# A change to a kernel

A Trainium2 kernel in raw Bass. Each change is traced through the code before it is run; then its result is given, and at the end why.

## The inputs

From the reference program:

~~~python
kernel_name = 'mk_adaln_d1_jaxref_r8_065c93'
~~~

The reference program's inputs, by name, type and shape:

~~~text
L0_attn_hidden_states: float32 [4, 1024, 128]
L0_attn_q_a: float32 [16, 128, 64]
L0_attn_q_b: float32 [16, 64, 8]
L0_attn_k_a: float32 [16, 128, 64]
L0_attn_k_b: float32 [16, 64, 8]
L0_attn_v_w: float32 [128, 128]
L0_attn_v_b: float32 [128]
L0_attn_o_w: float32 [128, 128]
L0_attn_o_b: float32 [128]
L0_ffn_gate_w: float32 [128, 8]
L0_ffn_bias: float32 [8]
L0_ffn_up_w: float32 [8, 128, 512]
L0_ffn_up_b: float32 [8, 512]
L0_ffn_down_w: float32 [8, 512, 128]
L0_ffn_down_b: float32 [8, 128]
L0_ffn_sw_up: float32 [128, 512]
L0_ffn_sb_up: float32 [512]
L0_ffn_sw_down: float32 [512, 128]
L0_ffn_sb_down: float32 [128]
L0_c: float32 [4, 128]
L0_wmod: float32 [128, 768]
~~~

## The kernel

This version passes the check below. Parts that the changes do not touch are left out, as marked.

~~~python
import concourse.bass as bass
from concourse import mybir
# ... lines 3 to 8 stand in the diff
B, T, D, H, R = 4, 1024, 128, 16, 64
HD = D // H
P = 128
TT = T // P
NT = B * TT
CH = 512
NC = B * T // CH
HG = 4
NG = H // HG
# ... lines 18 to 23 stand in the diff
KB = KA + 3
SCALE = float(HD) ** -0.5
# ... lines 26 to 39 left out
NR = len(ROWS)
# ... lines 41 to 44 left out
LEAD = 12
XR = 3
PR = 4
# ... lines 48 to 50 left out
    row_at = NR + LEAD
# ... lines 52 to 119 left out
XBANK = exp_banks()
SLOT_BYTES = 18 * 16
PART_BYTES = 3 * 16
PV_FREE = PR
# ... lines 124 to 129 stand in the diff
            return ctx.enter_context(nc.sbuf_tensor(name, shape, dt))
        def sem(name):
            return ctx.enter_context(nc.semaphore(name))
# ... lines 133 to 140 stand in the diff
        hT = sb("hT", [P, 2, CH])
        qf = sb("qf", [P, 2, CH])
        rest = sb("rest", [P, 2, CH])
        parts = sb("parts", [P, 2, 3, CH], BF16)
        o_sb = sb("o_sb", [P, 2, CH])
# ... lines 146 to 155 left out
        ident = sb("ident", [P, P])
# ... lines 157 to 159 left out
        ones16 = sb("ones16", [16, T], BF16)
        wq = sb("wq", [P, D])
        wk = sb("wk", [P, D])
        wv = sb("wv", [P, D])
        wo = sb("wo", [P, D])
# ... lines 165 to 170 left out
        wm = sb("wm", [P, 6 * D])
        modT = sb("modT", [P, 6, B])
        modc = sb("modc", [P, 2])
        gates = sb("gates", [P, 2, B, D])
        gw = sb("gw", [P, E])
        gb_sb = sb("gb_sb", [1, E])
        ub = sb("ub", [P, NE, IT])
        db_sb = sb("db_sb", [NE, D])
        score = sb("score", [P, NT, E])
        below = sb("below", [P, E, E])
        rank = sb("rank", [P, NT, E])
        wsum = sb("wsum", [P, NT])
        wts = sb("wts", [P, NT, NE])
        st2 = sb("st2", [P, NT, 6])
# ... lines 185 to 190 stand in the diff
        qaT_sb = probs[:, 0:1024].rearrange("p (n d) -> p n d", n=8)
        kaT_sb = probs[:, 1024:2048].rearrange("p (n d) -> p n d", n=8)
        qbd = probs[:, 2048:2176].rearrange("p (n d) -> p n d", n=8)
# ... lines 194 to 211 stand in the diff
        waited_pool = sem("waited_pool")
        waited_dve = sem("waited_dve")
# ... lines 214 to 225 left out
        silu_done = sem("silu_done")
# ... lines 227 to 234 stand in the diff
        var_done = sem("var_done")
# ... lines 236 to 242 left out
        vg_done = sem("vg_done")
# ... lines 244 to 248 left out
        exp_done = sem("exp_done")
        tri_done = sem("tri_done")
        pv_done = sem("pv_done")
        out_copied = sem("out_copied")
        rden_done = sem("rden_done")
        ffn_loaded = sem("ffn_loaded")
        bias_loaded = sem("bias_loaded")
# ... lines 256 to 263 left out
        h2_filled = sem("h2_filled")
# ... lines 265 to 267 left out
        route_step = sem("route_step")
        wts_done = sem("wts_done")
        wt_filled = sem("wt_filled")
# ... lines 271 to 280 stand in the diff
        block = ctx.enter_context(nc.Block())
        xt = x.rearrange("(n p) d -> p n d", p=P)
        ot = out.rearrange("(n p) d -> p n d", p=P)
        def batches(eng, body):
# ... lines 285 to 290 stand in the diff
            return NU * (NG * b + q) + PV_FREE
        def exps(b, q, u):
            return NX * (NG * b + q) + sum(COLS_PER_UNIT[:u + 1]) + XR
        @block.sync
        def _(sp):
# ... lines 296 to 304 left out
            sp.dma_start(ob_sb[:, :], o_b).then_inc(small_loaded, 16)
            sp.dma_start(gw[:, :], gate_w).then_inc(small_loaded, 16)
            sp.dma_start(gb_sb[:, :], gate_b).then_inc(small_loaded, 16)
            sp.dma_start(x_sb[:, TT:NT, :], xt[:, TT:NT, :]).then_inc(x_rest, 16)
            sp.dma_start(ub[:, 0:E, :], up_b).then_inc(bias_loaded, 16)
# ... lines 310 to 315 stand in the diff
                    dst = parts_dram[bass.ds(b, 1), side, part, :, :, CH * c:CH * c + CH]
                    sp.dma_start(dst.rearrange("b h d t -> (b h d) t"), parts[:, side, part, :])\
# ... lines 318 to 340 left out
            def body(b, last):
                for s in PLAN[last]:
# ... lines 343 to 351 left out
                    if not last and s == ("exp", 1, 8, 0):
                        for side in range(2):
                            sp.wait_ge(parts_stored[side], 2 * PART_BYTES * (b + 2))
                        sp.wait_ge(exp_filled, NX * (NG * b + 1))
                        load_slot(b + 1, 0)
                if not last:
                    sp.wait_ge(exp_filled, NX * NG * (b + 1))
                    load_slot(b + 1, NG - 1)
# ... lines 360 to 370 stand in the diff
                    sp.dma_start(ot[:, bass.ds(TT * b + 4 * cc, 4), :], fin[:, cc, :, :]).then_inc(stored, 16)
            sp.wait_ge(stored, 16 * (NC + 1))
        @block.gpsimd
        def _(pool):
            pool.memset(ident[:, :], 0.0).then_inc(consts_zeroed, 1)
            pool.memset(identb[:, :], 0.0).then_inc(consts_zeroed, 1)
# ... lines 377 to 379 left out
            pool.memset(vg[:, :, :, :, :], 0.0).then_inc(consts_zeroed, 1)
            pool.wait_ge(consts_zeroed, 6)
            for m in (ident, identb):
                pool.affine_select(out=m[:, :], in_=m[:, :], compare_op=ALU.not_equal, fill=1.0, base=0,
                                   pattern=[[-1, P]], channel_multiplier=1).then_inc(consts_made, 1)
            pool.affine_select(out=maskb[:, :], in_=maskb[:, :], compare_op=ALU.is_ge, fill=NEG, base=0,
                               pattern=[[-1, P]], channel_multiplier=1).then_inc(consts_made, 1)
# ... lines 387 to 392 stand in the diff
                pool.tensor_tensor(rstd[:, c, :], rstd[:, c, :], mhalf[:, 0:4], ALU.pow).then_inc(rstd_done, 1)
# ... lines 394 to 437 left out
            def body(b, last):
                for s in PLAN[last]:
                    if s[0] == "exp":
# ... lines 441 to 444 left out
                        if u in DIAG and k == COLS_PER_UNIT[u] - 1:
                            pool.wait_ge(exp_done, exps(b, q, u))
                            pool.sem_inc(waited_pool, 1)
                            pool.affine_select(out=pr4[:, u % PR, :, 0:P], in_=pr4[:, u % PR, :, 0:P],
                                               compare_op=ALU.is_ge, fill=0.0, base=0,
                                               pattern=[[0, HG], [1, P]], channel_multiplier=-1)\
# ... lines 451 to 459 left out
                if not last:
                    pool.wait_ge(turn_free, turn(b, last, ("prep", "v", 1)) + 1)
                    pool.wait_ge(pv_done, units(b, NG - 1))
                    group_v(b + 1, 0)
# ... lines 464 to 469 stand in the diff
            act.dma_start(kaT_sb, kaT).then_inc(lowrank_loaded, 16)
# ... lines 471 to 526 left out
            for c in range(NC):
                b = c // 2
                act.wait_ge(h2_filled, c + 1)
                act.activation(h2T[:, CH * c:CH * c + CH], ps[4 + c % 2][:, :], ACT.Identity,
                               bias=modT[:, 3, b:b + 1], scale=modT[:, 4, b:b + 1]).then_inc(h2_done, 1)
# ... lines 532 to 551 stand in the diff
            pe.wait_ge(lowrank_loaded, 16 * 6)
            for side, (a, bd) in enumerate(((qaT_sb, qbd), (kaT_sb, kbd))):
                for n in range(8):
                    m = mm(ps[0][:, D * side + 16 * n:D * side + 16 * n + 16], a[:, n, :], bd[:, n, :],
                           start=True, stop=True)
            m.then_inc(qk_folded, 1)
# ... lines 558 to 566 stand in the diff
            pe.wait_ge(ones_made, 2)
            pe.wait_ge(ones_stored, 48)
            def prep(b, c, what, t):
# ... lines 570 to 572 left out
                if what == "norm":
                    pe.wait_ge(norm_done, m + 1)
                    for n in range(4):
                        last = tr(turn_bank[:, P * n:P * n + P], xn[:, c, n, :], ident[:, :])
# ... lines 577 to 674 left out
            for c in range(NC):
# ... lines 676 to 678 left out
                for n in range(4):
                    m = tr(ps[4 + c % 2][:, P * n:P * n + P], xn2[:, 4 * c + n, :], ident[:, :])
                m.then_inc(h2_filled, 1)
            for n in range(NT):
                pe.wait_ge(h2_done, n // 4 + 1)
# ... lines 684 to 691 stand in the diff
                for n in range(4):
                    m = tr(ps[c % 2][0:NE, P * n:P * n + P], wts[:, 4 * c + n, :], ident[:, :])
                m.then_inc(wt_filled, 1)
                if c >= 2:
                    pe.wait_ge(acc_started, c - 1)
                pe.wait_ge(wt_copied, c + 1)
                for n in range(4):
                    m = mm(ps[2 + c % 2][:, P * n:P * n + P], wT[:, c % 2, P * n:P * n + P], db_sb[:, :],
# ... lines 700 to 723 stand in the diff
            dve.memset(ones16[:, :], 1.0).then_inc(ones_made, 1)
            dve.memset(ones[:, :], 1.0).then_inc(ones_made, 1)
            def stat(b, c):
                m = 2 * b + c
                for t in range(4):
                    ins = dve.bn_stats(stats[:, c, t, :], x_sb[:, bass.ds(TT * b + 4 * c + t, 1), :].rearrange(
# ... lines 730 to 733 left out
                for t in range(4):
                    ins = dve.bn_aggr(mv[:, c, t, :], stats[:, c, t, :])
# ... lines 736 to 760 left out
            dve.tensor_copy(wq[:, :], ps[0][:, 0:D]).then_inc(qk_copied, 1)
            dve.tensor_copy(wk[:, :], ps[0][:, D:2 * D]).then_inc(qk_copied, 1)
            dve.wait_ge(mod_filled, 1)
            dve.tensor_copy(modT[:, :, :], ps[1][:, 0:6 * B].rearrange("p (j b) -> p j b", j=6)).then_inc(mod_step, 1)
            dve.wait_ge(mod_step, 1)
# ... lines 766 to 771 stand in the diff
                dve.tensor_scalar(sign_flat[:, j], ps[2 + j][:, :], 0.0, 2.0, ALU.is_ge, ALU.mult).then_inc(mod_step, 1)
            dve.wait_ge(mod_step, 4)
            for j in range(2):
                dve.scalar_tensor_tensor(out=gate_flat[:, j], in0=sign_flat[:, j], scalar=-1.0, in1=ps[2 + j][:, :],
                                         op0=ALU.add, op1=ALU.mult).then_inc(mod_step, 1)
# ... lines 777 to 779 left out
            dve.scalar_tensor_tensor(out=gate_flat[:, :], in0=sign_flat[:, :], scalar=-1.0, in1=gate_flat[:, :],
                                     op0=ALU.add, op1=ALU.mult).then_inc(mod_step, 1)
# ... lines 782 to 790 stand in the diff
                i, c0, w, h0, nh = ROWS[f]
                n = NR * (NG * b + q) + f
                dve.wait_ge(row_filled, n + 1)
                dve.tensor_reduce(rowmax[:, q % 2, h0:h0 + nh, i, c0 // CH], row_bank[f % 2][:, 0:w * nh].rearrange(
                    "p (h s) -> p h s", h=nh), AX.X, ALU.max).then_inc(row_free, 1)
# ... lines 796 to 861 left out
            dve.tensor_tensor(equal, equal, below[:, :, :].unsqueeze(1).broadcast_to([P, NT, E, E]), ALU.mult)\
                .then_inc(route_step, 1)
            dve.wait_ge(route_step, 5)
            dve.tensor_tensor(larger, larger, equal, ALU.add).then_inc(route_step, 1)
# ... lines 866 to 925 stand in the diff
# ... lines 926 to 931 left out
    arrays = dict(
# ... lines 933 to 937 left out
        sw_up=a["ffn_sw_up"], sb_up=a["ffn_sb_up"].reshape(IT, P).T, sw_down=a["ffn_sw_down"],
# ... lines 939 to 947 left out
~~~

## The check

Each version is built for the chip and then run in the instruction-level simulator with its race detector on. The run must end, and the outputs must be finite and agree with the reference within bounds. A version can fail by a data race, a semaphore race, a deadlock, NaN or inf, wrong values, a read of memory that it has not written, or a refusal by the build. The simulator fills memory that was never written with NaN and refuses most reads of bytes that still belong to an earlier tile.

## Change 1, to the kernel above

~~~diff
--- before.py
+++ after.py
@@ -3,6 +3,8 @@
 from contextlib import ExitStack
 F32 = mybir.dt.float32
 BF16 = mybir.dt.bfloat16
+U32 = mybir.dt.uint32
+I32 = mybir.dt.int32
 ALU = mybir.AluOpType
 ACT = mybir.ActivationFunctionType
 AX = mybir.AxisListType
@@ -18,6 +20,14 @@
 E, I = 8, 512
 NE = E + 1
 IT = I // P
+F32_ROW = D + 2
+W_COL, DEST_COL = D, D + 1
+SLOTS = 256
+ST = SLOTS // P
+MOST = B * T // SLOTS
+NS = 2 * MOST + E - 1
+NOWHERE = 1 << 20
+SCHUNK = 4
 EPS = 1e-5
 NEG = -1.0e30
 KA = 9 * HD
@@ -124,6 +134,8 @@
 def adaln_block(nc, x, qaT, kaT, qb, kb, vwT, owT, v_b, o_b, cT, wmod, gate_w, gate_b,
                 up_w, up_b, down_w, down_b, sw_up, sb_up, sw_down, sb_down, out):
     parts_dram = nc.dram_tensor("qk_parts", [B, 2, 3, H, HD, T], BF16).ap()
+    routed_dram = nc.dram_tensor("routed_rows", [NS * SLOTS, F32_ROW], F32).ap()
+    result_dram = nc.dram_tensor("routed_results", [2 * B * T, D], F32).ap()
     ctx = ExitStack()
     with ctx:
         def sb(name, shape, dt=F32):
@@ -133,8 +145,7 @@
         x_sb = sb("x_sb", [P, NT, D])
         y_all = sb("y_all", [P, NT, D])
         v_all = sb("v_all", [P, NT, D])
-        QS = sb("QS", [P, NG * HG * T], BF16)
-        KS = sb("KS", [P, NG * HG * T], BF16)
+        QK = sb("QK", [P, 2 * NG * HG * T], BF16)
         probs = sb("probs", [P, PR * HG * CH])
         vg = sb("vg", [P, 2, TT, HG, 32])
         xn = sb("xn", [P, 2, 4, D])
@@ -185,6 +196,17 @@
         mv2 = sb("mv2", [P, NT, 2])
         rs2 = sb("rs2", [P, NT])
         amax = sb("amax", [P, 2, 4])
+        scale_row = sb("scale_row", [P, B, D])
+        empty_row = sb("empty_row", [P, F32_ROW])
+        earlier = sb("earlier", [P, P])
+        tile_start = sb("tile_start", [P, MOST])
+        tile_number = sb("tile_number", [1, NS])
+        expert_tiles = sb("expert_tiles", [P, 3, E])
+        expert_f = sb("expert_f", [1, NS])
+        expert_of = sb("expert_of", [1, NS], I32)
+        row_at = sb("row_at", [P, 2, NT], U32)
+        ubr = sb("ubr", [P, 4, IT])
+        QS, KS = QK[:, 0:NG * HG * T], QK[:, NG * HG * T:2 * NG * HG * T]
         QS4 = QS[:, :].rearrange("p (g h t) -> p g h t", g=NG, h=HG)
         KS4 = KS[:, :].rearrange("p (g h t) -> p g h t", g=NG, h=HG)
         pr4 = probs[:, :].rearrange("p (s h t) -> p s h t", s=PR, h=HG)
@@ -194,18 +216,45 @@
         kbd = probs[:, 2176:2304].rearrange("p (n d) -> p n d", n=8)
         siluB = probs[:, 2304:2304 + B * P].rearrange("p (b m) -> p b m", b=B)
         gsign = probs[:, 2816:2816 + 2 * B * D].rearrange("p (j b d) -> p j b d", j=2, b=B)
-        uw = QS[:, 0:NE * I * 2].bitcast(F32).rearrange("p (e i) -> p e i", e=NE)
-        dw = KS[:, 0:NE * I * 2].bitcast(F32).rearrange("p (e c h) -> p e c h", e=NE, c=IT)
-        spare = QS[:, NE * I * 2:].bitcast(F32)
-        wT = spare[0:NE, 0:2 * CH].rearrange("e (s t) -> e s t", s=2)
-        fin = spare[:, 2 * CH:4 * CH].rearrange("p (s n d) -> p s n d", s=2, n=4)
+        qk = QK[:, :].bitcast(F32)
+        rows_end = NT * 2 * F32_ROW
+        h2rows = qk[:, 0:rows_end].rearrange("p (n r d) -> p n r d", n=NT, r=2)
+        routed = qk[:, 0:2 * NT * D].rearrange("p (r n d) -> p r n d", r=2, n=NT)
+        at = rows_end + E * I
+        uw = qk[:, rows_end:at].rearrange("p (e i) -> p e i", e=E)
+        shared_uw = qk[:, at:at + I]
+        shared_dw = qk[:, at + I:at + 2 * I].rearrange("p (c h) -> p c h", c=IT)
+        at += 2 * I
+        larger = QK[:, 2 * at:2 * at + NT * E * E].rearrange("p (n e f) -> p n e f", n=NT, e=E)
+        equal = QK[:, 2 * at + NT * E * E:2 * at + 2 * NT * E * E].rearrange("p (n e f) -> p n e f", n=NT, e=E)
+        fin = qk[:, at:at + 2 * CH].rearrange("p (s n d) -> p s n d", s=2, n=4)
+        shift_row = wm[:, 0:B * D].rearrange("p (b d) -> p b d", b=B)
+        not_first = wm[:, B * D:B * D + E * NT].rearrange("p (e n) -> p e n", e=E)
+        ones128 = wo
+        by_rank = xn[:, :, :, :].rearrange("p a n d -> p (a n d)").rearrange("p (a n e) -> p a n e", a=4, n=NT)
+        qf_flat = qf[:, :, :].rearrange("p a t -> p (a t)")
+        chosen = qf_flat[:, 0:NT * E].rearrange("p (n e) -> p n e", n=NT)
+        position = qf_flat[:, NT * E:2 * NT * E].rearrange("p (n e) -> p n e", n=NT)
+        totals = qf_flat[:, NT * E:2 * NT * E].rearrange("p (e n) -> p e n", e=E)
+        running = qf_flat[:, 2 * NT * E:3 * NT * E].rearrange("p (e n) -> p e n", e=E)
+        before_tile = qf_flat[:, 3 * NT * E:4 * NT * E].rearrange("p (e n) -> p e n", e=E)
+        picked = wk[:, 0:4 * NT].rearrange("p (a n) -> p a n", a=4)
+        filled = wq[:, 0:E * MOST].rearrange("p (e k) -> p e k", e=E)
+        past = ones16[0:1, 0:2 * NS * E].bitcast(F32).rearrange("p (k e) -> p k e", k=NS)
+        dw = v_all[:, :, :].rearrange("p (e c) h -> p e c h", e=E)
+        wT = rest[0:NE, :, :]
         yT = probs[:, 0:NT * P]
-        xn2 = probs[:, NT * P:2 * NT * P].rearrange("p (n d) -> p n d", n=NT)
-        h2T = v_all[:, :, :].rearrange("p n d -> p (n d)")
+        h2T = probs[:, NT * P:2 * NT * P]
+        xn2 = h2rows[:, :, 0, 0:D]
         acc = y_all
         hact = probs[:, 0:2 * IT * CH].rearrange("p (s c t) -> p s c t", s=2, c=IT)
-        larger = probs[:, 4096:4096 + NT * E * E].rearrange("p (n e f) -> p n e f", n=NT, e=E)
-        equal = probs[:, 6144:6144 + NT * E * E].rearrange("p (n e f) -> p n e f", n=NT, e=E)
+        vg_flat = vg[:, :, :, :, :].rearrange("p s j h d -> p (s j h d)")
+        ur = vg_flat[:, 0:2 * I].rearrange("p (s i) -> p s i", s=2)
+        dr = vg_flat[:, 2 * I:4 * I].rearrange("p (s c h) -> p s c h", s=2, c=IT)
+        slot_rows = parts[:, :, :, :].rearrange("p s a t -> p (s a t)")[:, 0:2 * SCHUNK * ST * F32_ROW].bitcast(F32)\
+            .rearrange("p (s t d) -> p s t d", s=SCHUNK, t=ST)
+        slotT = hT[:, :, 0:SLOTS]
+        slot_out = o_sb[:, :, :].rearrange("p a t -> p (a t)").rearrange("p (s t d) -> p s t d", s=SCHUNK, t=ST)
         ps = [ctx.enter_context(nc.psum_tensor(f"bank{n}", [P, CH], F32)) for n in range(8)]
         row_bank, exp_bank, out_bank, turn_bank = ps[0:2], ps[2:5], ps[5:7], ps[7]
         turn_b16 = turn_bank[0:3 * HG * TT, 0:P // 2].bitcast(BF16)
@@ -227,8 +276,10 @@
         qk_folded = sem("qk_folded")
         qk_copied = sem("qk_copied")
         mod_filled = sem("mod_filled")
+        o_folded = sem("o_folded")
         mod_step = sem("mod_step")
         mod_done = sem("mod_done")
+        modrow_done = sem("modrow_done")
         turn_filled = sem("turn_filled")
         turn_free = sem("turn_free")
         stat_step = sem("stat_step")
@@ -271,10 +322,36 @@
         wt_copied = sem("wt_copied")
         bias_filled = sem("bias_filled")
         acc_started = sem("acc_started")
-        up_filled = sem("up_filled")
-        act_done = sem("act_done")
-        down_filled = sem("down_filled")
-        acc_done = sem("acc_done")
+        prefilled = sem("prefilled")
+        route_consts = sem("route_consts")
+        chosen_ready = sem("chosen_ready")
+        counted = sem("counted")
+        shared_loaded = sem("shared_loaded")
+        totals_done = sem("totals_done")
+        table_done = sem("table_done")
+        positions_done = sem("positions_done")
+        row_weight_done = sem("row_weight_done")
+        dest_made = sem("dest_made")
+        scaled_rows = sem("scaled_rows")
+        h2rows_done = sem("h2rows_done")
+        second_rows = sem("second_rows")
+        rows_sent = sem("rows_sent")
+        shared_up = sem("shared_up")
+        shared_gelu = sem("shared_gelu")
+        shared_down = sem("shared_down")
+        shared_copied = sem("shared_copied")
+        slot_rows_loaded = [sem(f"slot_rows_loaded{k}") for k in range(SCHUNK)]
+        slotT_filled = sem("slotT_filled")
+        slotT_copied = sem("slotT_copied")
+        up_copied = sem("up_copied")
+        down_copied = sem("down_copied")
+        slot_gelu = sem("slot_gelu")
+        slot_up = sem("slot_up")
+        slot_down = sem("slot_down")
+        slot_weighted = sem("slot_weighted")
+        results_sent = [sem(f"results_sent{k}") for k in range(SCHUNK)]
+        results_loaded = [sem(f"results_loaded{c}") for c in range(NC)]
+        rank0_added = sem("rank0_added")
         fin_step = sem("fin_step")
         fin_done = sem("fin_done")
         stored = sem("stored")
@@ -285,6 +362,14 @@
             with eng.Fori(0, B - 1) as b:
                 body(b, False)
             body(B - 1, True)
+        def slot_tiles(eng, step):
+            for k in range(SCHUNK):
+                step(0, k, False)
+            with eng.Fori(1, NS // SCHUNK) as turn_of_ring:
+                for k in range(SCHUNK):
+                    step(turn_of_ring, k, False)
+            for k in range(NS % SCHUNK):
+                step(NS // SCHUNK, k, True)
         def turn(b, last, step):
             return TURN0 + LOOP_TURNS * b + TURN[last][step]
         def units(b, q):
@@ -310,6 +395,9 @@
             sp.dma_start(ub[:, E, :], sb_up).then_inc(bias_loaded, 16)
             sp.dma_start(db_sb[0:E, :], down_b).then_inc(bias_loaded, 16)
             sp.dma_start(db_sb[E:NE, :], sb_down).then_inc(bias_loaded, 16)
+            sp.wait_ge(route_consts, 6)
+            sp.dma_start(routed_dram.rearrange("(n p) d -> p n d", p=P),
+                         empty_row[:, :].unsqueeze(1).broadcast_to([P, NS * ST, F32_ROW])).then_inc(prefilled, 16)
             def store_parts(b, c, side):
                 sp.wait_ge(split_done, 2 * (2 * b + c) + side + 1)
                 for part in range(3):
@@ -360,11 +448,28 @@
             batches(sp, body)
             sp.wait_ge(exp_filled, NX * NG * B)
             sp.wait_ge(row_filled, NR * NG * B)
-            sp.dma_start(uw[:, 0:E, :], up_w).then_inc(ffn_loaded, 16)
-            sp.dma_start(uw[:, E, :], sw_up).then_inc(ffn_loaded, 16)
+            sp.dma_start(shared_uw, sw_up).then_inc(shared_loaded, 16)
+            sp.dma_start(shared_dw, sw_down.rearrange("(c p) h -> p c h", p=P)).then_inc(shared_loaded, 16)
+            sp.dma_start(uw, up_w).then_inc(ffn_loaded, 16)
+            sp.wait_ge(vg_done, NG * B)
             for e in range(E):
                 sp.dma_start(dw[:, e, :, :], down_w[e, :, :].rearrange("(c p) h -> p c h", p=P)).then_inc(ffn_loaded, 16)
-            sp.dma_start(dw[:, E, :, :], sw_down.rearrange("(c p) h -> p c h", p=P)).then_inc(ffn_loaded, 16)
+            sp.wait_ge(rows_sent, 16 * 2 * NT)
+            rd = routed_dram.rearrange("(n t p) d -> p n t d", t=ST, p=P)
+            def load(j, k, peeled):
+                if not isinstance(j, int) or j > 0:
+                    sp.wait_ge(results_sent[k], 16 * ST * j)
+                sp.dma_start(slot_rows[:, k, :, :],
+                             rd[:, bass.ds(SCHUNK * j + k, 1), :, :].rearrange("p n t d -> p (n t) d"))\
+                  .then_inc(slot_rows_loaded[k], 16)
+            slot_tiles(sp, load)
+            for k in range(SCHUNK):
+                sp.wait_ge(results_sent[k], 16 * ST * ((NS + SCHUNK - 1 - k) // SCHUNK))
+            res = result_dram.rearrange("(r n p) d -> p r n d", r=2, p=P)
+            for c in range(NC):
+                for r in range(2):
+                    sp.dma_start(routed[:, r, 4 * c:4 * c + 4, :], res[:, r, 4 * c:4 * c + 4, :])\
+                      .then_inc(results_loaded[c], 16)
             with sp.Fori(0, B) as b:
                 for cc in range(2):
                     sp.wait_ge(fin_done, 2 * b + cc + 1)
@@ -387,6 +492,18 @@
             pool.affine_select(out=below[:, :, :], in_=below[:, :, :], compare_op=ALU.is_gt, fill=0.0, base=0,
                                pattern=[[1, E], [-1, E]], channel_multiplier=0).then_inc(consts_made, 1)
             pool.memset(vg[:, :, :, :, HD:HD + 1], 1.0).then_inc(vg_ready, 1)
+            pool.memset(earlier[:, :], 1.0).then_inc(route_consts, 1)
+            pool.memset(empty_row[:, :], 0.0).then_inc(route_consts, 1)
+            pool.wait_ge(route_consts, 2)
+            pool.iota(empty_row[:, DEST_COL:DEST_COL + 1].bitcast(U32), pattern=[[0, 1]], base=NOWHERE,
+                      channel_multiplier=0).then_inc(route_consts, 1)
+            pool.sem_inc(waited_pool, 1)
+            pool.affine_select(out=earlier[:, :], in_=earlier[:, :], compare_op=ALU.is_gt, fill=0.0, base=0,
+                               pattern=[[1, P]], channel_multiplier=-1).then_inc(route_consts, 1)
+            pool.iota(tile_start[:, :], pattern=[[SLOTS, MOST]], base=0, channel_multiplier=0,
+                      allow_small_or_imprecise_dtypes=True).then_inc(route_consts, 1)
+            pool.iota(tile_number[:, :], pattern=[[1, NS]], base=0, channel_multiplier=0,
+                      allow_small_or_imprecise_dtypes=True).then_inc(route_consts, 1)
             def norm(b, c):
                 m = 2 * b + c
                 pool.wait_ge(var_done, m + 1)
@@ -464,6 +581,47 @@
             batches(pool, body)
             pool.wait_ge(var2_done, 1)
             pool.tensor_tensor(rs2[:, :], rs2[:, :], mhalf[:, :], ALU.pow).then_inc(rs2_done, 1)
+            pool.iota(h2rows[:, :, :, DEST_COL].bitcast(U32), pattern=[[P, NT], [B * T, 2]], base=0,
+                      channel_multiplier=1).then_inc(dest_made, 1)
+            for c in range(NC):
+                pool.wait_ge(h2_filled, c + 1)
+                xc = xn2[:, 4 * c:4 * c + 4, :]
+                for step, (row, op) in enumerate(((1, ALU.mult), (0, ALU.add))):
+                    if step:
+                        pool.wait_ge(scaled_rows, c + 1)
+                    pool.tensor_tensor(xc, xc, (shift_row, scale_row)[row][:, c // 2, :].unsqueeze(1).broadcast_to([P, 4, D]), op)\
+                        .then_inc((scaled_rows, h2rows_done)[step], 1)
+            pool.wait_ge(prefilled, 16)
+            pool.wait_ge(dest_made, 1)
+            pool.wait_ge(positions_done, 1)
+            for r in range(2):
+                for n in range(NT):
+                    if n % 4 == 0:
+                        if r == 0:
+                            pool.wait_ge(h2rows_done, n // 4 + 1)
+                        else:
+                            pool.wait_ge(second_rows, n // 4 + 1)
+                    pool.indirect_dma_start(routed_dram, bass.IndirectOffsetOnAxis(ap=row_at[:, r, n:n + 1], axis=0),
+                                            h2rows[:, n, r, :], None).then_inc(rows_sent, 16)
+            def send(j, k, peeled):
+                pool.wait_ge(slot_weighted, SCHUNK * j + k + 1 + 2)
+                pool.sem_inc(waited_pool, 1)
+                for t in range(ST):
+                    pool.indirect_dma_start(
+                        result_dram, bass.IndirectOffsetOnAxis(ap=slot_rows[:, k, t, DEST_COL:DEST_COL + 1].bitcast(U32),
+                                                               axis=0),
+                        slot_out[:, k, t, :], None, bounds_check=2 * B * T - 1, oob_is_err=False)\
+                        .then_inc(results_sent[k], 16)
+            slot_tiles(pool, send)
+            for m in range(NC + 1):
+                if m < NC:
+                    pool.wait_ge(results_loaded[m], 32)
+                    a = acc[:, 4 * m:4 * m + 4, :]
+                    pool.tensor_tensor(a, a, routed[:, 0, 4 * m:4 * m + 4, :], ALU.add).then_inc(rank0_added, 1)
+                if m >= 1:
+                    pool.wait_ge(fin_step, 6 * m)
+                    pool.tensor_tensor(fin[:, (m - 1) % 2, :, :], fin[:, (m - 1) % 2, :, :],
+                                       x_sb[:, 4 * m - 4:4 * m, :], ALU.add).then_inc(fin_done, 1)
         @block.scalar
         def _(act):
             act.dma_start(qaT_sb, qaT).then_inc(lowrank_loaded, 16)
@@ -532,20 +690,54 @@
             act.wait_ge(gate_filled, 1)
             act.activation(score[:, :, :], ps[6][:, 0:NT * E].rearrange("p (n e) -> p n e", n=NT), ACT.Exp,
                            scale=-1.0).then_inc(gate_exp, 1)
+            act.wait_ge(bias_loaded, 64)
+            def shared(c, first=False, copies=True):
+                par = c % 2 if isinstance(c, int) else c[1]
+                n = c if isinstance(c, int) else c[0]
+                for i in range(IT):
+                    act.wait_ge(shared_up, IT * n + i + 1)
+                    act.wait_ge(shared_down, n + 1)
+                    act.activation(hact[:, par, i, :], ps[i][:, :], ACT.Gelu, bias=ub[:, E, i:i + 1])\
+                        .then_inc(shared_gelu, 1)
+                if not first:
+                    copy_out(n - 1, 1 - par)
+                act.wait_ge(h2rows_done, n + 1)
+                act.activation(h2rows[:, bass.ds(4 * n, 4), 1, 0:D], h2rows[:, bass.ds(4 * n, 4), 0, 0:D], ACT.Copy)\
+                    .then_inc(second_rows, 1)
+            def copy_out(n, par):
+                act.wait_ge(shared_down, n + 1 + 2)
+                act.activation(acc[:, bass.ds(4 * n, 4), :].rearrange("p n d -> p (n d)"), ps[4 + par][:, :], ACT.Copy)\
+                    .then_inc(shared_copied, 1)
+            shared(0, first=True)
+            shared(1)
+            with act.Fori(1, NC // 2) as j:
+                for par in range(2):
+                    shared((2 * j + par, par))
+            copy_out(NC - 1, 1)
             for c in range(NC):
                 act.wait_ge(wt_filled, c + 1)
                 if c >= 2:
                     act.wait_ge(bias_filled, c - 1)
                 act.activation(wT[:, c % 2, :], ps[c % 2][0:NE, :], ACT.Copy).then_inc(wt_copied, 1)
-            act.wait_ge(bias_loaded, 64)
-            with act.Fori(0, B) as b:
-                for n in range(2 * NE):
-                    e = n % NE
-                    act.wait_ge(down_filled, 2 * NE * b + n + 1)
-                    for i in range(IT):
-                        act.wait_ge(up_filled, IT * (2 * NE * b + n) + i + 1)
-                        act.activation(hact[:, n % 2, i, :], ps[i][:, :], ACT.Gelu, bias=ub[:, e, i:i + 1])\
-                            .then_inc(act_done, 1)
+            def take(j, k):
+                act.wait_ge(slotT_filled, SCHUNK * j + k + 1)
+                act.activation(slotT[:, k % 2, :], ps[6 + k % 2][:, 0:SLOTS], ACT.Copy).then_inc(slotT_copied, 1)
+            def gelus(j, k):
+                act.wait_ge(up_copied, SCHUNK * j + k + 1)
+                act.wait_ge(slot_down, SCHUNK * j + k + 1)
+                for m in range(IT):
+                    act.wait_ge(slot_up, IT * (SCHUNK * j + k) + m + 1)
+                    act.activation(hact[:, k % 2, m, 0:SLOTS], ps[m][:, 0:SLOTS], ACT.Gelu,
+                                   bias=ubr[:, k % 4, m:m + 1]).then_inc(slot_gelu, 1)
+            take(0, 0)
+            take(0, 1)
+            gelus(0, 0)
+            def step(j, k, peeled):
+                if not peeled or k + 2 < NS % SCHUNK:
+                    take(j, k + 2)
+                if not peeled or k + 1 < NS % SCHUNK:
+                    gelus(j, k + 1)
+            slot_tiles(act, step)
         @block.tensor
         def _(pe):
             mm, tr = nc.tensor.matmul, nc.tensor.transpose
@@ -558,9 +750,9 @@
             pe.wait_ge(silu_done, 1)
             for j in range(6):
                 mm(ps[1][:, B * j:B * j + B], wm[:, D * j:D * j + D], silu[:, 2, :], start=True, stop=True)
-            for j in range(2):
+            for bank, j in ((2, 2), (3, 5), (4, 3), (5, 4)):
                 for b in range(B):
-                    m = mm(ps[2 + j][:, D * b:D * b + D], siluB[:, b, :], wm[:, D * (3 * j + 2):D * (3 * j + 3)],
+                    m = mm(ps[bank][:, D * b:D * b + D], siluB[:, b, :], wm[:, D * j:D * j + D],
                            start=True, stop=True)
             m.then_inc(mod_filled, 1)
             pe.wait_ge(consts_made, 4)
@@ -684,8 +876,35 @@
                 mm(ps[6][:, E * n:E * n + E], h2T[:, P * n:P * n + P], gw[:, :], start=True, stop=False)
                 m = mm(ps[6][:, E * n:E * n + E], ones[:, :], gb_sb[:, :], start=False, stop=True)
             m.then_inc(gate_filled, 1)
+            pe.wait_ge(shared_loaded, 32)
+            def shared_ups(n, par):
+                for i in range(IT):
+                    pe.wait_ge(shared_gelu, IT * n + i + 1)
+                    mm(ps[i][:, :], shared_uw[:, P * i:P * i + P], h2T[:, bass.ds(CH * n, CH)],
+                       start=True, stop=True).then_inc(shared_up, 1)
+            def shared_downs(n, par):
+                pe.wait_ge(shared_gelu, IT * (n + 2))
+                pe.wait_ge(shared_copied, n + 1)
+                for t in range(4):
+                    for i in range(IT):
+                        m = mm(ps[4 + par][:, P * t:P * t + P], hact[:, par, i, P * t:P * t + P],
+                               shared_dw[:, i, :], start=(i == 0), stop=(i == IT - 1))
+                m.then_inc(shared_down, 1)
+            shared_ups(0, 0)
+            shared_ups(1, 1)
+            shared_downs(0, 0)
+            pe.wait_ge(chosen_ready, 1)
+            picks = chosen[:, :, :].rearrange("p n e -> p (n e)")
+            mm(ps[7][:, 0:NT * E], earlier[:, :], picks, start=True, stop=True)
+            mm(ps[7][:, NT * E:2 * NT * E], ones128[:, :], picks, start=True, stop=True).then_inc(counted, 1)
+            with pe.Fori(1, NC // 2) as j:
+                for par in range(2):
+                    shared_ups(2 * j + par, par)
+                    shared_downs(2 * j + par - 1, 1 - par)
+            shared_downs(NC - 1, 1)
             pe.wait_ge(wts_done, 2)
             pe.wait_ge(bias_loaded, 64)
+            pe.wait_ge(shared_gelu, IT * (NC + 1))
             for c in range(NC):
                 if c >= 2:
                     pe.wait_ge(wt_copied, c - 1)
@@ -700,24 +919,36 @@
                            start=True, stop=True)
                 m.then_inc(bias_filled, 1)
             pe.wait_ge(acc_started, NC)
-            pe.wait_ge(ffn_loaded, 16 * (3 + E))
-            with pe.Fori(0, B) as b:
-                def up(n):
-                    for i in range(IT):
-                        pe.wait_ge(act_done, IT * (2 * NE * b + n) + i + 1)
-                        mm(ps[i][:, :], uw[:, n % NE, P * i:P * i + P], h2T[:, bass.ds(T * b + CH * (n // NE), CH)],
-                           start=True, stop=True).then_inc(up_filled, 1)
-                up(0)
-                for n in range(2 * NE):
-                    if n + 1 < 2 * NE:
-                        up(n + 1)
-                    pe.wait_ge(act_done, IT * (2 * NE * b + n) + IT + IT)
-                    pe.wait_ge(acc_done, 2 * NE * b + n + 1)
-                    for t in range(4):
-                        for i in range(IT):
-                            m = mm(ps[4 + n % 2][:, P * t:P * t + P], hact[:, n % 2, i, P * t:P * t + P],
-                                   dw[:, n % NE, i, :], start=(i == 0), stop=(i == IT - 1))
-                    m.then_inc(down_filled, 1)
+            def turn_rows(j, k):
+                pe.wait_ge(slot_rows_loaded[k % SCHUNK], 16 * (j + k // SCHUNK + 1))
+                pe.wait_ge(slotT_copied, SCHUNK * j + k + 1)
+                for t in range(ST):
+                    m = tr(ps[6 + k % 2][:, P * t:P * t + P], slot_rows[:, k % SCHUNK, t, 0:D], ident[:, :])
+                m.then_inc(slotT_filled, 1)
+            def up(j, k):
+                pe.wait_ge(up_copied, SCHUNK * j + k + 1)
+                pe.wait_ge(slotT_copied, SCHUNK * j + k + 1 + 2)
+                for m in range(IT):
+                    pe.wait_ge(slot_gelu, IT * (SCHUNK * j + k) + m + 1)
+                    mm(ps[m][:, 0:SLOTS], ur[:, k % 2, P * m:P * m + P], slotT[:, k % 2, :],
+                       start=True, stop=True).then_inc(slot_up, 1)
+            turn_rows(0, 0)
+            turn_rows(0, 1)
+            up(0, 0)
+            def step(j, k, peeled):
+                if not peeled or k + 2 < NS % SCHUNK:
+                    turn_rows(j, k + 2)
+                if not peeled or k + 1 < NS % SCHUNK:
+                    up(j, k + 1)
+                pe.wait_ge(slot_gelu, IT * (SCHUNK * j + k + 2))
+                pe.wait_ge(down_copied, SCHUNK * j + k + 1)
+                pe.wait_ge(slot_weighted, SCHUNK * j + k + 1)
+                for t in range(ST):
+                    for m in range(IT):
+                        last = mm(ps[4 + k % 2][:, P * t:P * t + P], hact[:, k % 2, m, P * t:P * t + P],
+                                  dr[:, k % 2, m, :], start=(m == 0), stop=(m == IT - 1))
+                last.then_inc(slot_down, 1)
+            slot_tiles(pe, step)
         @block.vector
         def _(dve):
             dve.memset(probs[:, 2048:2304], 0.0).then_inc(lowrank_zeroed, 1)
@@ -766,6 +997,12 @@
             dve.tensor_scalar(modT[:, 1:5:3, :], modT[:, 1:5:3, :], 1.0, None, ALU.add).then_inc(mod_step, 1)
             dve.wait_ge(mod_step, 2)
             dve.tensor_copy(modc[:, :], modT[:, 0:2, 0:1].rearrange("p j b -> p (j b)")).then_inc(mod_done, 1)
+            dve.tensor_copy(wm[:, 0:B * D], ps[4][:, :]).then_inc(modrow_done, 1)
+            dve.tensor_scalar(scale_row[:, :, :].rearrange("p b d -> p (b d)"), ps[5][:, :], 1.0, None, ALU.add)\
+                .then_inc(modrow_done, 1)
+            dve.memset(not_first[:, :, :], 1.0).then_inc(modrow_done, 1)
+            dve.wait_ge(modrow_done, 3)
+            dve.memset(not_first[:, :, 0:1], 0.0)
             gate_flat = gates[:, :, :, :].rearrange("p j b d -> p j (b d)")
             sign_flat = gsign[:, :, :, :].rearrange("p j b d -> p j (b d)")
             for j in range(2):
@@ -782,9 +1019,12 @@
             dve.wait_ge(mod_step, 8)
             dve.tensor_tensor(wog[:, :, :], gates[:, 0, :, :], wo[:, :].unsqueeze(1).broadcast_to([P, B, D]), ALU.mult)
             dve.tensor_tensor(obg[:, :, :], gates[0:1, 0, :, :], ob_sb[:, :].unsqueeze(1).broadcast_to([1, B, D]),
-                              ALU.mult)
-            for free, count in ((exp_done, XR), (pv_done, PV_FREE), (out_copied, 2), (act_done, IT), (acc_done, 2),
-                                (down_filled, 2), (stored, 16)):
+                              ALU.mult).then_inc(o_folded, 1)
+            dve.wait_ge(o_folded, 1)
+            dve.memset(ones128[:, :], 1.0)
+            for free, count in ((exp_done, XR), (pv_done, PV_FREE), (out_copied, 2), (shared_gelu, IT),
+                                (shared_down, 2), (shared_copied, 1), (slotT_copied, 2), (slot_gelu, IT),
+                                (slot_down, 2), (slot_weighted, 2), (stored, 16)):
                 dve.sem_inc(free, count)
             dve.memset(wts[:, :, E:NE], 1.0)
             def row_max(b, q, f):
@@ -866,60 +1106,125 @@
             dve.wait_ge(route_step, 6)
             dve.tensor_reduce(rank[:, :, :], larger, AX.X, ALU.add).then_inc(route_step, 1)
             dve.wait_ge(route_step, 7)
-            dve.scalar_tensor_tensor(out=rank[:, :, :].rearrange("p n e -> p (n e)"),
-                                     in0=rank[:, :, :].rearrange("p n e -> p (n e)"), scalar=1.5,
-                                     in1=score[:, :, :].rearrange("p n e -> p (n e)"),
+            flat = "p n e -> p (n e)"
+            dve.tensor_scalar(chosen[:, :, :], rank[:, :, :], 1.5, None, ALU.is_lt).then_inc(chosen_ready, 1)
+            dve.scalar_tensor_tensor(out=wts[:, :, 0:E], in0=rank[:, :, :], scalar=1.5, in1=score[:, :, :],
                                      op0=ALU.is_lt, op1=ALU.mult).then_inc(route_step, 1)
             dve.wait_ge(route_step, 8)
-            dve.tensor_reduce(wsum[:, :], rank[:, :, :], AX.X, ALU.add).then_inc(route_step, 1)
+            dve.tensor_reduce(wsum[:, :], wts[:, :, 0:E], AX.X, ALU.add).then_inc(route_step, 1)
             dve.wait_ge(route_step, 9)
             dve.tensor_scalar(wsum[:, :], wsum[:, :], 1e-6, None, ALU.add).then_inc(route_step, 1)
             dve.wait_ge(route_step, 10)
             dve.reciprocal(wsum[:, :], wsum[:, :]).then_inc(route_step, 1)
             dve.wait_ge(route_step, 11)
-            dve.tensor_tensor(wts[:, :, 0:E], rank[:, :, :], wsum[:, :].unsqueeze(2).broadcast_to([P, NT, E]), ALU.mult)\
+            dve.tensor_tensor(wts[:, :, 0:E], wts[:, :, 0:E], wsum[:, :].unsqueeze(2).broadcast_to([P, NT, E]), ALU.mult)\
                 .then_inc(wts_done, 2)
+            dve.wait_ge(wts_done, 2)
+            for r in range(2):
+                dve.scalar_tensor_tensor(out=by_rank[:, 2 + r, :, :], in0=rank[:, :, :], scalar=float(r),
+                                         in1=wts[:, :, 0:E], op0=ALU.is_equal, op1=ALU.mult).then_inc(route_step, 1)
+            dve.wait_ge(counted, 1)
+            dve.tensor_copy(totals[:, :, :], ps[7][:, NT * E:2 * NT * E].rearrange("p (n e) -> p e n", n=NT))                .then_inc(totals_done, 1)
+            dve.wait_ge(totals_done, 1)
+            within = ps[7][:, 0:NT * E].rearrange("p (n e) -> p n e", n=NT)
+            dve.tensor_tensor_scan(running[:, :, :].rearrange("p e n -> p (e n)"),
+                                   not_first[:, :, :].rearrange("p e n -> p (e n)"),
+                                   totals[:, :, :].rearrange("p e n -> p (e n)"), 0.0, ALU.mult, ALU.add)\
+                .then_inc(route_step, 1)
+            dve.wait_ge(route_step, 14)
+            dve.tensor_tensor(filled[:, :, :], running[:, :, NT - 1:NT].broadcast_to([P, E, MOST]),
+                              tile_start[:, :].unsqueeze(1).broadcast_to([P, E, MOST]), ALU.is_gt)\
+                .then_inc(route_step, 1)
+            dve.tensor_tensor(before_tile[:, :, :], running[:, :, :], totals[:, :, :], ALU.subtract).then_inc(route_step, 1)
+            dve.wait_ge(route_step, 16)
+            dve.tensor_reduce(expert_tiles[:, 0, :], filled[:, :, :], AX.X, ALU.add).then_inc(route_step, 1)
+            dve.wait_ge(route_step, 17)
+            dve.tensor_tensor_scan(expert_tiles[:, 1, :], ones128[:, 0:E], expert_tiles[:, 0, :], 0.0,
+                                   ALU.mult, ALU.add).then_inc(route_step, 1)
+            dve.wait_ge(route_step, 18)
+            dve.tensor_tensor(expert_tiles[:, 2, :], expert_tiles[:, 1, :], expert_tiles[:, 0, :], ALU.subtract)\
+                .then_inc(route_step, 1)
+            dve.wait_ge(route_step, 19)
+            dve.scalar_tensor_tensor(out=before_tile[:, :, :],
+                                     in0=expert_tiles[:, 2, :].unsqueeze(2).broadcast_to([P, E, NT]),
+                                     scalar=float(SLOTS), in1=before_tile[:, :, :], op0=ALU.mult, op1=ALU.add)\
+                .then_inc(route_step, 1)
+            dve.wait_ge(route_step, 20)
+            dve.tensor_tensor(position[:, :, :], within, before_tile[:, :, :].rearrange("p e n -> p n e"), ALU.add)\
+                .then_inc(route_step, 1)
+            dve.wait_ge(route_step, 21)
+            for r in range(2):
+                dve.scalar_tensor_tensor(out=by_rank[:, r, :, :], in0=rank[:, :, :], scalar=float(r),
+                                         in1=position[:, :, :], op0=ALU.is_equal, op1=ALU.mult).then_inc(route_step, 1)
+            dve.wait_ge(route_step, 23)
+            dve.tensor_reduce(picked[:, :, :], by_rank[:, :, :, :], AX.X, ALU.add).then_inc(route_step, 1)
+            dve.wait_ge(route_step, 24)
+            dve.tensor_copy(h2rows[:, :, :, W_COL], picked[:, 2:4, :].rearrange("p r n -> p n r"))
+            dve.tensor_copy(row_at[:, :, :], picked[:, 0:2, :]).then_inc(positions_done, 1)
+            dve.tensor_tensor(past[:, :, :], tile_number[:, :].unsqueeze(2).broadcast_to([1, NS, E]),
+                              expert_tiles[0:1, 1, :].unsqueeze(1).broadcast_to([1, NS, E]), ALU.is_ge)\
+                .then_inc(route_step, 1)
+            dve.wait_ge(route_step, 25)
+            dve.tensor_reduce(expert_f[:, :], past[:, :, :], AX.X, ALU.add).then_inc(route_step, 1)
+            dve.wait_ge(route_step, 26)
+            dve.tensor_scalar(expert_of[:, :], expert_f[:, :], float(E - 1), None, ALU.min).then_inc(table_done, 1)
+            def copy_up(j, k):
+                e = dve.value_load(expert_of[0:1, bass.ds(SCHUNK * j + k, 1)], min_val=0, max_val=E - 1)
+                dve.tensor_copy(ubr[:, k % 4, :], ub[:, bass.ds(e, 1), :].rearrange("p n d -> p (n d)"))
+                dve.tensor_copy(ur[:, k % 2, :], uw[:, bass.ds(e, 1), :].rearrange("p n d -> p (n d)"))\
+                    .then_inc(up_copied, 1)
+            def copy_down(j, k):
+                e = dve.value_load(expert_of[0:1, bass.ds(SCHUNK * j + k, 1)], min_val=0, max_val=E - 1)
+                dve.tensor_copy(dr[:, k % 2, :, :].rearrange("p c h -> p (c h)"),
+                                dw[:, bass.ds(e, 1), :, :].rearrange("p n c h -> p (n c h)")).then_inc(down_copied, 1)
+            dve.wait_ge(table_done, 1)
+            dve.wait_ge(bias_loaded, 64)
+            dve.wait_ge(ffn_loaded, 16 * (1 + E))
+            copy_up(0, 0)
+            copy_down(0, 0)
+            copy_up(0, 1)
+            copy_down(0, 1)
             for c in range(NC):
                 dve.wait_ge(bias_filled, c + 1)
-                dve.tensor_copy(acc[:, 4 * c:4 * c + 4, :].rearrange("p n d -> p (n d)"), ps[2 + c % 2][:, :])\
-                    .then_inc(acc_started, 1)
-            with dve.Fori(0, B) as b:
-                for n in range(2 * NE):
-                    cc, e = n // NE, n % NE
-                    k = 2 * NE * b + n
-                    dve.wait_ge(down_filled, k + 1 + 2)
-                    dve.wait_ge(acc_done, k + 2)
-                    for t in range(4):
-                        tile = acc[:, bass.ds(TT * b + 4 * cc + t, 1), :].rearrange("p n d -> p (n d)")
-                        w = wts[:, bass.ds(TT * b + 4 * cc + t, 1), e:e + 1].rearrange("p n e -> p (n e)")
-                        ins = dve.scalar_tensor_tensor(out=tile, in0=ps[4 + n % 2][:, P * t:P * t + P], scalar=w,
-                                                       in1=tile, op0=ALU.mult, op1=ALU.add)
-                    ins.then_inc(acc_done, 1)
-                    if e == NE - 1:
-                        dve.wait_ge(acc_done, k + 3)
-                        dve.sem_inc(waited_dve, 1)
-                        m = 2 * b + cc
-                        sums = acc[:, bass.ds(TT * b + 4 * cc, 4), :]
-                        dve.tensor_reduce(amax[:, cc, :], sums, AX.X, ALU.max, apply_absolute_value=True)\
-                            .then_inc(fin_step, 1)
-                        dve.wait_ge(fin_step, 5 * m + 1)
-                        dve.tensor_scalar(amax[:, cc, :], amax[:, cc, :], 0.1, 1e-6, ALU.mult, ALU.add)\
-                            .then_inc(fin_step, 1)
-                        dve.wait_ge(fin_step, 5 * m + 2)
-                        dve.reciprocal(amax[:, cc, :], amax[:, cc, :]).then_inc(fin_step, 1)
-                        dve.wait_ge(fin_step, 5 * m + 3)
-                        dve.tensor_scalar(amax[:, cc, :], amax[:, cc, :], 0.1, None, ALU.mult).then_inc(fin_step, 1)
-                        dve.wait_ge(fin_step, 5 * m + 4)
-                        dve.wait_ge(stored, 16 * (2 * b + 1))
-                        gb = gates[:, 1, bass.ds(b, 1), :].rearrange("p n d -> p (n d)")
-                        for t in range(4):
-                            tile = acc[:, bass.ds(TT * b + 4 * cc + t, 1), :].rearrange("p n d -> p (n d)")
-                            ins = dve.scalar_tensor_tensor(out=fin[:, cc, t, :], in0=tile, scalar=amax[:, cc, t:t + 1],
-                                                           in1=gb, op0=ALU.mult, op1=ALU.mult)
-                        ins.then_inc(fin_step, 1)
-                        dve.wait_ge(fin_step, 5 * m + 5)
-                        dve.tensor_tensor(fin[:, cc, :, :], fin[:, cc, :, :], x_sb[:, bass.ds(TT * b + 4 * cc, 4), :],
-                                          ALU.add).then_inc(fin_done, 1)
+                dve.wait_ge(shared_copied, c + 1 + 1)
+                a = acc[:, 4 * c:4 * c + 4, :].rearrange("p n d -> p (n d)")
+                dve.tensor_tensor(a, ps[2 + c % 2][:, :], a, ALU.add).then_inc(acc_started, 1)
+            dve.wait_ge(slot_up, IT)
+            copy_up(0, 2)
+            def step(j, k, peeled):
+                dve.wait_ge(slot_down, SCHUNK * j + k + 1 + 2)
+                if not isinstance(j, int) or j > 0:
+                    dve.wait_ge(results_sent[k], 16 * ST * j)
+                for t in range(ST):
+                    last = dve.tensor_scalar(slot_out[:, k, t, :], ps[4 + k % 2][:, P * t:P * t + P],
+                                             slot_rows[:, k, t, W_COL:W_COL + 1], None, ALU.mult)
+                last.then_inc(slot_weighted, 1)
+                if not peeled or k + 2 < NS % SCHUNK:
+                    copy_down(j, k + 2)
+                if not peeled or k + 3 < NS % SCHUNK:
+                    copy_up(j, k + 3)
+            slot_tiles(dve, step)
+            for m in range(NC):
+                cc = m % 2
+                sums = acc[:, 4 * m:4 * m + 4, :]
+                dve.wait_ge(rank0_added, m + 1)
+                dve.tensor_tensor(sums, sums, routed[:, 1, 4 * m:4 * m + 4, :], ALU.add).then_inc(fin_step, 1)
+                dve.wait_ge(fin_step, 6 * m + 1)
+                dve.tensor_reduce(amax[:, cc, :], sums, AX.X, ALU.max, apply_absolute_value=True).then_inc(fin_step, 1)
+                dve.wait_ge(fin_step, 6 * m + 2)
+                dve.tensor_scalar(amax[:, cc, :], amax[:, cc, :], 0.1, 1e-6, ALU.mult, ALU.add).then_inc(fin_step, 1)
+                dve.wait_ge(fin_step, 6 * m + 3)
+                dve.reciprocal(amax[:, cc, :], amax[:, cc, :]).then_inc(fin_step, 1)
+                dve.wait_ge(fin_step, 6 * m + 4)
+                dve.tensor_scalar(amax[:, cc, :], amax[:, cc, :], 0.1, None, ALU.mult).then_inc(fin_step, 1)
+                dve.wait_ge(fin_step, 6 * m + 5)
+                if m >= 2:
+                    dve.wait_ge(stored, 16 * m)
+                for t in range(4):
+                    ins = dve.scalar_tensor_tensor(out=fin[:, cc, t, :], in0=acc[:, 4 * m + t, :],
+                                                   scalar=amax[:, cc, t:t + 1], in1=gates[:, 1, m // 2, :],
+                                                   op0=ALU.mult, op1=ALU.mult)
+                ins.then_inc(fin_step, 1)
 def kernel(**inputs):
     import numpy as np
     import concourse.bacc as bacc
~~~

### Trace

1. Diff, in order.
 - Constants: SLOTS=256, ST=2, MOST=16, NS=39, rows of 130 floats, SCHUNK=4.
 - DRAM: `routed_dram` (9984 rows) and `result_dram` (8192 rows).
 - SBUF: `QK` replaces `QS`+`KS`; ten small buffers are added; many views of old buffers (`wm`, `wo`, `xn`, `qf`, `wq`, `wk`, `vg`, `parts`, `hT`, `o_sb`, `probs`, `v_all`).
 - Semaphores: shared-expert, routing, slot-ring and result ones.
 - SP: prefill, weights, slot loads, result loads. Pool: constants, token rows, scatters, final adds. ACT: shared GELUs, slot copies and GELUs. PE: modulation in banks 2-5, shared expert, counting in bank 7, slot matmuls. DVE: routing tables, weight copies, weighting, final normalisation.

2. Do the views fit? `QK` has 32768 bf16, or 16384 floats. `rows_end`=32*2*130=8320; `uw` ends at 12416; the shared weights end at 13440; `larger` and `equal` are bf16 26880 to 30976; `fin` is floats 13440 to 14464. `fin` reuses `larger` after routing is done. `by_rank` is 1024 of 1024 floats in `xn`; `ur`+`dr` is 2048 of 2048 in `vg`; `slot_rows` is 4160 bf16 bytes-pairs against `parts`' 3072?

3. Correction of that last sum: the slice is `0:2*SCHUNK*ST*F32_ROW` = 2*4*2*130 = 2080 bf16, giving 1040 floats, which is 4*2*130. It fits in 3072. `past` needs 624 of 1024 bf16. `not_first` ends at 768 of `wm`'s 768. New buffers add about 4 KiB per partition; the total cannot be formed.

4. Modulation: banks 4 and 5 are filled before `m.then_inc(mod_filled, 1)`. DVE reads them, then `dve.wait_ge(modrow_done, 3)`, and only later seeds `exp_done` and `out_copied`. So attention cannot overwrite them early. `wm` is overwritten after `mod_filled`, when PE has read it. `wo` becomes ones only after `dve.wait_ge(o_folded, 1)`. `shift_row` holds j=3 and `scale_row` j=4 plus one, matching `modT[:, 3]` and `modT[:, 4]`.

5. Shared expert, seeds gelu 4, down 2, copied 1. Up 0 needs gelu 1 to 4. Up 1 needs 5 to 8, after tile 0's GELUs. Down 0 needs gelu 8 and copied 1. Is down 1's `shared_copied` 2 a deadlock? ACT reaches `copy_out(0)` in `shared(1)` after GELUs that need down 2 (seeded), and the copy needs down 3, given by down 0. It closes. Last: down 7 needs gelu 36 = 4+32 and copied 8 = 1+7, from copies 0 to 6. Then `copy_out(7, 1)` gives 9, which DVE's `c + 1 + 1` at c=7 requires.

6. Routing counts: `route_step` is 7, then 8 to 11, by_rank 12 and 13, scan 14, then 15/16, 17, 18, 19, 20, 21, 22/23, 24, 25, 26. Each wait matches. `earlier[p,i]` is 1 for i>p, so the matmul counts earlier tokens. `position` overwrites `totals` only after wait 16 has covered the subtract. Tiles total at most 32+7=39=NS. Bank 7 is reused by `turn_rows(0, 1)` only after `pe.wait_ge(acc_started, NC)`, issued by DVE after `position`.

7. Token rows: Pool scales `xn2` in place after `h2_filled`, so PE has read it, and waits `scaled_rows` between its two ops. The scatter waits `prefilled`, `dest_made`, `positions_done`, `h2rows_done`, `second_rows`. SP waits `rows_sent` 1024 = 16*64, the full total, before loading tiles.

8. Slot ring. Tiles 0..3, then j=1..8, then peeled 36, 37, 38. `copy_up` for 38 happens at j=8, k=3 (k+3=6, `ur[0]`, `ubr[2]`); `copy_down` for 38 at peeled k=0. PE's up(idx+1) precedes down(idx), so DVE's wait for down idx also frees `ur[(idx+1)%2]`. Up 3 at step 2 needs `up_copied` 4, given in DVE step 0: no cycle. ACT's take(2) follows gelus(0), which waited for up 0, so `slotT[0]` is free. A slot's `slot_rows` reload waits `results_sent[k]` 32*j, and no send of round j can exist before that load. The per-slot DMA semaphores therefore have one possible set of increments at each wait. Final counts are 10,10,10,9 rounds, as the formula gives.

9. Results: `routed` covers floats 0 to 8192, over `h2rows` whose scatters are done. Each `results_loaded[c]` gets two DMAs and is awaited at 32, the full count.

10. Final loop: DVE gives six `fin_step` per m; waits 6m+1..6m+5 match. Pool at iteration m does rank-0 add m, then waits `fin_step` 6m and finishes `fin` of m-1. DVE at m needs `rank0_added` m+1, which comes before that wait: no deadlock.

11. Reuse of `fin[:, cc]`: DVE waits `dve.wait_ge(stored, 16 * m)` for m>=2, seed 16. At m=2 this is 32: the seed plus store 0's sixteen. Can another increment meet it? Store 1 requires `fin_done` 2, which Pool gives at its iteration 2 after `fin_step` 12, DVE's last instruction for m=1. DVE then runs m=2's add, reduce, scaling, reciprocal and scaling before the wait. Nothing holds store 1 back until that wait has passed, and SP issues it with only `sp.wait_ge(fin_done, 2 * b + cc + 1)`, never waiting for store 0.

12. So stores 0 and 1 can be in flight together on one semaphore, and 32 can be reached with part of store 1's increments while store 0 still reads `fin[:, 0]`. The Trainium skill's DMA page says completion is not FIFO per issuing engine, and warns that two DMAs sharing one semaphore let an early completion of the later fill the count. SP's order closes nothing. Does the old constant do the same? The old wait, `16 * (2 * b + 1)`, at cc=0 asked for every store issuable by then; at cc=1 it repeated a value already passed. It was unambiguous. The new one is ambiguous at m=2 through 7: at m=7, 112 is the seed plus stores 0 to 5 while store 6 may be running.

13. Ranking: the arithmetic, bounds and ring traces close. The remaining fault is the shared `stored` count, met near the end, with a possible overwrite of `fin` as its consequence. Space and omitted lines stay uncertain, and so does whether the detector credits SP with queue order. The forecast is a semaphore race on `stored`.

Verdict before the run: it fails with a semaphore race (chance of passing: 27 in 100).

### Result

The version failed with a semaphore race.

~~~text
SemaphoreRace: DVE (I-9761) waits for semaphore $216 stored >= 32, which can be met by SP (I-565) (incremented it to 32) and also by SP (I-575) (incremented it to 48): on hardware the wait may pass after either.
~~~

## Trying a fix

Steps 11 and 12 found it. The wait is DVE's `dve.wait_ge(stored, 16 * m)` at m=2, asking for 32. SP's I-565 is store 0, which raises `stored` from the seeded 16 to 32; SP's I-575 is store 1, which takes it to 48.

~~~diff
--- before.py
+++ after.py
@@ -355,5 +355,5 @@
         fin_step = sem("fin_step")
         fin_done = sem("fin_done")
-        stored = sem("stored")
+        stored = [sem(f"stored{k}") for k in range(2)]
         block = ctx.enter_context(nc.Block())
         xt = x.rearrange("(n p) d -> p n d", p=P)
@@ -474,6 +474,7 @@
                 for cc in range(2):
                     sp.wait_ge(fin_done, 2 * b + cc + 1)
-                    sp.dma_start(ot[:, bass.ds(TT * b + 4 * cc, 4), :], fin[:, cc, :, :]).then_inc(stored, 16)
-            sp.wait_ge(stored, 16 * (NC + 1))
+                    sp.dma_start(ot[:, bass.ds(TT * b + 4 * cc, 4), :], fin[:, cc, :, :]).then_inc(stored[cc], 16)
+            for cc in range(2):
+                sp.wait_ge(stored[cc], 16 * (NC // 2))
         @block.gpsimd
         def _(pool):
@@ -1025,5 +1026,5 @@
             for free, count in ((exp_done, XR), (pv_done, PV_FREE), (out_copied, 2), (shared_gelu, IT),
                                 (shared_down, 2), (shared_copied, 1), (slotT_copied, 2), (slot_gelu, IT),
-                                (slot_down, 2), (slot_weighted, 2), (stored, 16)):
+                                (slot_down, 2), (slot_weighted, 2)):
                 dve.sem_inc(free, count)
             dve.memset(wts[:, :, E:NE], 1.0)
@@ -1220,5 +1221,5 @@
                 dve.wait_ge(fin_step, 6 * m + 5)
                 if m >= 2:
-                    dve.wait_ge(stored, 16 * m)
+                    dve.wait_ge(stored[cc], 16 * (m // 2))
                 for t in range(4):
                     ins = dve.scalar_tensor_tensor(out=fin[:, cc, t, :], in0=acc[:, 4 * m + t, :],
~~~

Each half of `fin` now has its own count. At m the wait covers the m // 2 earlier stores of that half, and store m comes only after `fin_done` m + 1, so after the wait. The last waits ask for 64, all four stores of a half. The seed goes with its guard left at m >= 2. One more semaphore beyond $216 should fit in 256. The tail after m=2 and the final values are untested, the main risk left. Chance of passing: 88 in 100.

The patched version passed the check.

The run confirms the diagnosis for the check; the patched version was not run on a chip. The patch cures the fault: each half's wait now counts all stores that its own semaphore can have had by then. Stores of different halves may still overlap. It costs one more semaphore and takes back no part of the change. The tail past m=2 and the output values, left open by the forecast, passed too.

## Why change 1 failed

The rule that decides is that a later DMA's increment, which the wait does not count, is safe only when it is ordered after the wait, or after the increments that the wait counted. The Trainium skill's DMA page gives the reason: completion is not FIFO per issuing engine, and a later DMA's early completions can fill a shared count. A chip would be exposed too. Before the change, `16 * (2 * b + 1)` at cc = 0 left no issued store uncounted.

The trace in hindsight. The forecast was right, and steps 11 and 12 decided it. Step 2's "4160" for `slot_rows` holds only as a count of bytes; step 3 replaces it by 2080 bf16, which fits in 3072.

The runs settle two of step 13's doubts: the version was built, so space sufficed, and the checker gave SP's issue order no credit. The other rings and waits that steps 4 to 10 closed stand unchanged in the patched version, which passed with no second fault.

To carry over. When the value awaited on a DMA's completion count changes, recheck at that wait which stores may already be issued. If a store that the wait does not count can be in flight beside the awaited one, order it after the wait or after the awaited store's completion, or give each buffer its own semaphore, as the patch does.
